# Reordering of GpSimd norm work in the expert phase, and spreading the last batch's second-layer preparation over more loop trips in halves

A Trainium2 kernel in raw Bass, reviewed for correctness before it was run.

## The reference

~~~python
import numpy as np
import jax
import jax.numpy as jnp
def _softmax(x, axis=-1):
    return jax.nn.softmax(x, axis=axis)
def _gelu(x):
    return jax.nn.gelu(x, approximate=True)
def _silu(x):
    return jax.nn.silu(x)
def _sigmoid(x):
    return jax.nn.sigmoid(x)
def _layernorm(x, axis=-1, eps=1e-05):
    m = jnp.mean(x, axis=axis, keepdims=True)
    v = jnp.var(x, axis=axis, keepdims=True)
    return (x - m) / jnp.sqrt(v + eps)
def _scatter_add(tgt, idx, src, axis=0):
    return tgt.at[idx].add(src)
def _segment_sum(src, seg, n):
    return jax.ops.segment_sum(src, seg, n)
kernel_name = 'mk_adaln_d2_jaxref_r8_e86b7f'
def setup_inputs(seed: int=0):
    np.random.seed(seed)
    _w = jnp.asarray
    def _L0_attn_setup():
        import jax, jax.numpy as jnp
        import numpy as np
        B, N = (2, 256)
        H, R = (8, 64)
        IN_DIM, OUT_DIM = (64, 64)
        D = IN_DIM + OUT_DIM
        INIT = 1.0
        key = jax.random.key(seed)
        k1, k2, k3, k4 = jax.random.split(key, 4)
        x = jax.random.normal(k1, (B, N, D), dtype=jnp.float32)
        Wq = jax.random.normal(k2, (H * R, D), dtype=jnp.float32) * (INIT / np.sqrt(H * R * D))
        Wk = jax.random.normal(k3, (H * R, D), dtype=jnp.float32) * (INIT / np.sqrt(H * R * D))
        Wv = jax.random.normal(k4, (H * D, D), dtype=jnp.float32) * (INIT / np.sqrt(H * D * D))
        Wk = Wk.at[:, -1].set(0.0)
        rows = np.arange(1, H + 1) * D - 1
        Wv = Wv.at[rows, :IN_DIM].set(0.0)
        return {'x': x, 'Wq': Wq, 'Wk': Wk, 'Wv': Wv}
    _L0_attn_in = _L0_attn_setup()
    def _L0_ffn_setup():
        import jax, jax.numpy as jnp
        import numpy as np
        H = 8
        KD = 128
        TOPK = 8
        NUM_KEYS = 32
        N_EXPERTS = NUM_KEYS * NUM_KEYS
        N_DIM = 128
        BN_EPS = 1e-05
        def gelu_new(x):
            c = jnp.sqrt(jnp.asarray(2.0 / jnp.pi, x.dtype))
            return 0.5 * x * (1.0 + jnp.tanh(c * (x + 0.044715 * x * x * x)))
        key = jax.random.key(seed)
        ks = jax.random.split(key, 5)
        b, s = (2, 128)
        x = jax.random.normal(ks[0], (b, s, N_DIM), dtype=jnp.float32)
        w_q = jax.random.normal(ks[1], (N_DIM, 2 * H * KD), dtype=jnp.float32) * 0.02
        bn_gamma = jnp.ones((2 * H * KD,), dtype=jnp.float32)
        bn_beta = jnp.zeros((2 * H * KD,), dtype=jnp.float32)
        keys = jax.random.normal(ks[2], (H, NUM_KEYS, 2, KD), dtype=jnp.float32) * 0.02
        down_embed = jax.random.normal(ks[3], (N_EXPERTS, N_DIM), dtype=jnp.float32) * 0.02
        up_embed = jax.random.normal(ks[4], (N_EXPERTS, N_DIM), dtype=jnp.float32) * 0.02
        return {'x': x, 'w_q': w_q, 'bn_gamma': bn_gamma, 'bn_beta': bn_beta, 'keys': keys, 'down_embed': down_embed, 'up_embed': up_embed}
    _L0_ffn_in = _L0_ffn_setup()
    _L0_c = _w((lambda *s: np.random.randn(*s).astype(np.float32) * 0.05)(8, 128))
    _L0_wmod = _w((lambda *s: np.random.randn(*s).astype(np.float32) * 0.05)(128, 6 * 128) * 128 ** (-0.5))
    def _L1_attn_setup():
        import jax, jax.numpy as jnp
        import numpy as np
        EPS = 1e-12
        key = jax.random.key(seed)
        k1, k2 = jax.random.split(key)
        b, n, d = (4, 512, 128)
        x = jax.random.normal(k1, (b, n, d), dtype=jnp.float32)
        W_qkva = jax.random.normal(k2, (3 * d, d), dtype=jnp.float32) * 0.02
        gamma = jnp.ones((d,), dtype=jnp.float32)
        return {'x': x, 'W_qkva': W_qkva, 'gamma': gamma}
    _L1_attn_in = _L1_attn_setup()
    def _L1_ffn_setup():
        import jax, jax.numpy as jnp
        import numpy as np
        DIM = 128
        def _reference_tuple_inner(x, W_r, W_k, W_v, mu_r, mu_k):
            B, T, C = x.shape
            x_prev = jnp.concatenate([jnp.zeros((B, 1, C), x.dtype), x[:, :-1, :]], axis=1)
            xr = mu_r * x + (1.0 - mu_r) * x_prev
            xk = mu_k * x + (1.0 - mu_k) * x_prev
            r = jax.nn.sigmoid(jnp.einsum('btc,dc->btd', xr, W_r))
            k = jnp.einsum('btc,dc->btd', xk, W_k)
            k_act = jnp.square(jax.nn.relu(k))
            out = r * jnp.einsum('btc,dc->btd', k_act, W_v)
            new_state = x[:, -1, :]
            return (out, new_state)
        key = jax.random.key(seed)
        ks = jax.random.split(key, 6)
        B, T, C = (8, 256, DIM)
        x = jax.random.normal(ks[0], (B, T, C), dtype=jnp.float32)
        s = 1.0 / np.sqrt(C)
        W_r = jax.random.uniform(ks[1], (C, C), jnp.float32, -s, s)
        W_k = jax.random.uniform(ks[2], (C, C), jnp.float32, -s, s)
        W_v = jax.random.uniform(ks[3], (C, C), jnp.float32, -s, s)
        mu_r = jax.random.uniform(ks[4], (C,), jnp.float32)
        mu_k = jax.random.uniform(ks[5], (C,), jnp.float32)
        return {'x': x, 'W_r': W_r, 'W_k': W_k, 'W_v': W_v, 'mu_r': mu_r, 'mu_k': mu_k}
    _L1_ffn_in = _L1_ffn_setup()
    _L1_c = _w((lambda *s: np.random.randn(*s).astype(np.float32) * 0.05)(8, 128))
    _L1_wmod = _w((lambda *s: np.random.randn(*s).astype(np.float32) * 0.05)(128, 6 * 128) * 128 ** (-0.5))
    _d = {'L0_attn_x': _L0_attn_in['x'], 'L0_attn_Wq': _L0_attn_in['Wq'], 'L0_attn_Wk': _L0_attn_in['Wk'], 'L0_attn_Wv': _L0_attn_in['Wv'], 'L0_ffn_w_q': _L0_ffn_in['w_q'], 'L0_ffn_bn_gamma': _L0_ffn_in['bn_gamma'], 'L0_ffn_bn_beta': _L0_ffn_in['bn_beta'], 'L0_ffn_keys': _L0_ffn_in['keys'], 'L0_ffn_down_embed': _L0_ffn_in['down_embed'], 'L0_ffn_up_embed': _L0_ffn_in['up_embed'], 'L0_c': _L0_c, 'L0_wmod': _L0_wmod, 'L1_attn_W_qkva': _L1_attn_in['W_qkva'], 'L1_attn_gamma': _L1_attn_in['gamma'], 'L1_ffn_W_r': _L1_ffn_in['W_r'], 'L1_ffn_W_k': _L1_ffn_in['W_k'], 'L1_ffn_W_v': _L1_ffn_in['W_v'], 'L1_ffn_mu_r': _L1_ffn_in['mu_r'], 'L1_ffn_mu_k': _L1_ffn_in['mu_k'], 'L1_c': _L1_c, 'L1_wmod': _L1_wmod}
    _x0 = _d['L0_attn_x']
    _d['L0_attn_x'] = jax.random.normal(jax.random.fold_in(jax.random.key(seed), 1), (8, 1024, 128), dtype=_x0.dtype)
    del _x0
    return _d
def reference(L0_attn_x, L0_attn_Wq, L0_attn_Wk, L0_attn_Wv, L0_ffn_w_q, L0_ffn_bn_gamma, L0_ffn_bn_beta, L0_ffn_keys, L0_ffn_down_embed, L0_ffn_up_embed, L0_c, L0_wmod, L1_attn_W_qkva, L1_attn_gamma, L1_ffn_W_r, L1_ffn_W_k, L1_ffn_W_v, L1_ffn_mu_r, L1_ffn_mu_k, L1_c, L1_wmod):
    def _L0_attn_ref(x, Wq, Wk, Wv):
        import jax, jax.numpy as jnp
        import numpy as np
        B, N = (2, 256)
        H, R = (8, 64)
        IN_DIM, OUT_DIM = (64, 64)
        D = IN_DIM + OUT_DIM
        INIT = 1.0
        b, n, d = x.shape
        Q = (x @ Wq.T).reshape(b, n, H, R)
        K = (x @ Wk.T).reshape(b, n, H, R)
        V = (x @ Wv.T).reshape(b, n, H, d)
        attn = jnp.einsum('bnhr,bmhr->bhnm', Q, K)
        attn = jax.nn.softmax(attn, axis=-1)
        out = jnp.einsum('bhnm,bmhd->bnd', attn, V)
        return out
    def _L0_ffn_ref(x, w_q, bn_gamma, bn_beta, keys, down_embed, up_embed):
        import jax, jax.numpy as jnp
        import numpy as np
        H = 8
        KD = 128
        TOPK = 8
        NUM_KEYS = 32
        N_EXPERTS = NUM_KEYS * NUM_KEYS
        N_DIM = 128
        BN_EPS = 1e-05
        def gelu_new(x):
            c = jnp.sqrt(jnp.asarray(2.0 / jnp.pi, x.dtype))
            return 0.5 * x * (1.0 + jnp.tanh(c * (x + 0.044715 * x * x * x)))
        b, n, d = x.shape
        q = jnp.einsum('bnd,de->bne', x, w_q)
        mean = jnp.mean(q, axis=(0, 1))
        var = jnp.var(q, axis=(0, 1))
        q = (q - mean) * jax.lax.rsqrt(var + BN_EPS) * bn_gamma + bn_beta
        q = q.reshape(b, n, 2, H, KD).transpose(2, 0, 1, 3, 4)
        sim = jnp.einsum('pbnhd,hkpd->pbnhk', q, keys)
        sx, ix = jax.lax.top_k(sim[0], TOPK)
        sy, iy = jax.lax.top_k(sim[1], TOPK)
        all_scores = (sx[..., :, None] + sy[..., None, :]).reshape(b, n, H, TOPK * TOPK)
        all_indices = (ix[..., :, None] * NUM_KEYS + iy[..., None, :]).reshape(b, n, H, TOPK * TOPK)
        scores, pk = jax.lax.top_k(all_scores, TOPK)
        indices = jnp.take_along_axis(all_indices, pk, axis=-1)
        wd = down_embed[indices]
        wu = up_embed[indices]
        h = jnp.einsum('bnd,bnhkd->bnhk', x, wd)
        h = gelu_new(h)
        h = jax.nn.softmax(scores, axis=-1) * h
        out = jnp.einsum('bnhk,bnhkd->bnd', h, wu)
        return out
    def _L1_attn_ref(x, W_qkva, gamma):
        import jax, jax.numpy as jnp
        import numpy as np
        EPS = 1e-12
        d = gamma.shape[0]
        scale = d ** 0.5
        norm = jnp.maximum(jnp.linalg.norm(x, axis=-1, keepdims=True), EPS)
        xn = x / norm * scale * gamma
        h = jnp.einsum('bnd,ed->bne', xn, W_qkva)
        q, kv, a = jnp.split(h, 3, axis=-1)
        a = jax.nn.sigmoid(a)
        def binop(e_i, e_j):
            a_i, kv_i = e_i
            a_j, kv_j = e_j
            return (a_j * a_i, a_j * kv_i + kv_j)
        _, y = jax.lax.associative_scan(binop, (a, kv), axis=1)
        return q * y
    def _L1_ffn_ref(x, W_r, W_k, W_v, mu_r, mu_k):
        import jax, jax.numpy as jnp
        import numpy as np
        DIM = 128
        def _reference_tuple_inner(x, W_r, W_k, W_v, mu_r, mu_k):
            B, T, C = x.shape
            x_prev = jnp.concatenate([jnp.zeros((B, 1, C), x.dtype), x[:, :-1, :]], axis=1)
            xr = mu_r * x + (1.0 - mu_r) * x_prev
            xk = mu_k * x + (1.0 - mu_k) * x_prev
            r = jax.nn.sigmoid(jnp.einsum('btc,dc->btd', xr, W_r))
            k = jnp.einsum('btc,dc->btd', xk, W_k)
            k_act = jnp.square(jax.nn.relu(k))
            out = r * jnp.einsum('btc,dc->btd', k_act, W_v)
            new_state = x[:, -1, :]
            return (out, new_state)
        return _reference_tuple_inner(x, W_r, W_k, W_v, mu_r, mu_k)[0]
    x = L0_attn_x
    mod = (_silu(L0_c) @ L0_wmod).reshape(L0_c.shape[0], 6, 1, -1)
    sa, ca, ga, sb, cb, gb = (mod[:, 0], mod[:, 1], mod[:, 2], mod[:, 3], mod[:, 4], mod[:, 5])
    ga = (2 * (ga >= 0) - 1) * jnp.maximum(jnp.abs(ga), 0.25)
    gb = (2 * (gb >= 0) - 1) * jnp.maximum(jnp.abs(gb), 0.25)
    h = _layernorm(x, axis=-1) * (1 + ca) + sa
    x = x + ga * _L0_attn_ref(h, L0_attn_Wq, L0_attn_Wk, L0_attn_Wv)
    h = _layernorm(x, axis=-1) * (1 + cb) + sb
    x = x + gb * _L0_ffn_ref(h, L0_ffn_w_q, L0_ffn_bn_gamma, L0_ffn_bn_beta, L0_ffn_keys, L0_ffn_down_embed, L0_ffn_up_embed)
    mod = (_silu(L1_c) @ L1_wmod).reshape(L1_c.shape[0], 6, 1, -1)
    sa, ca, ga, sb, cb, gb = (mod[:, 0], mod[:, 1], mod[:, 2], mod[:, 3], mod[:, 4], mod[:, 5])
    ga = (2 * (ga >= 0) - 1) * jnp.maximum(jnp.abs(ga), 0.25)
    gb = (2 * (gb >= 0) - 1) * jnp.maximum(jnp.abs(gb), 0.25)
    h = _layernorm(x, axis=-1) * (1 + ca) + sa
    x = x + ga * _L1_attn_ref(h, L1_attn_W_qkva, L1_attn_gamma)
    h = _layernorm(x, axis=-1) * (1 + cb) + sb
    x = x + gb * _L1_ffn_ref(h, L1_ffn_W_r, L1_ffn_W_k, L1_ffn_W_v, L1_ffn_mu_r, L1_ffn_mu_k)
    return x
_drawn_inputs = setup_inputs
def setup_inputs(seed=0):
    import zlib
    import numpy as np
    out = dict(_drawn_inputs(seed))
    spreads = {'L0_ffn_bn_gamma': (1.0, 0.6), 'L0_ffn_bn_beta': (0.0, 0.8), 'L1_attn_gamma': (1.0, 0.6)}
    factors = {'L0_attn_Wq': 8.0,
     'L0_attn_Wk': 8.0,
     'L0_attn_Wv': 8.0,
     'L0_ffn_w_q': 8.0,
     'L0_ffn_keys': 8.0,
     'L0_ffn_down_embed': 8.0,
     'L0_ffn_up_embed': 8.0,
     'L0_c': 8.0,
     'L0_wmod': 8.0,
     'L1_attn_W_qkva': 3.322,
     'L1_ffn_W_r': 8.0,
     'L1_ffn_W_k': 2.98,
     'L1_ffn_W_v': 2.753,
     'L1_ffn_mu_r': 8.0,
     'L1_ffn_mu_k': 4.644}
    for name, (base, spread) in spreads.items():
        noise = np.random.default_rng([zlib.crc32(name.encode()), seed]).standard_normal(out[name].shape)
        drawn = base * np.exp(spread * noise) if base else spread * noise
        out[name] = jnp.asarray(drawn.astype(out[name].dtype))
    for name, factor in factors.items():
        out[name] = (out[name] * factor).astype(out[name].dtype)
    return out
~~~

## The kernel before

This version passed the check below.

Parts that the change does not touch are left out, as marked.

~~~python
from contextlib import ExitStack
import concourse.bass as bass
from concourse import mybir
P = 128
B, N, D = 8, 1024, 128
TB = N // P
TT = B * TB
H, R = 8, 64
G = 16
NK, TOPK = 32, 8
LAG, DEEP = 5, 8
ROW_STEPS = (4, 5, 6, 7, 8, 9, 11, 12)
OUT_0, OUT_1, WEIGHTS, MAXIMA = 2, 9, 13, 14
LOW_LAG = 2
LN_EPS, BN_EPS, NORM_EPS = 1e-5, 1e-5, 1e-12
HALF = N // 2
ROOT_D = float(D) ** 0.5
ALU = mybir.AluOpType
ACT = mybir.ActivationFunctionType
AX = mybir.AxisListType
F32 = mybir.dt.float32
F32R = mybir.dt.float32r
# ... lines 23 to 42 left out
def build_attention(nc, x_dram, cT, wmod, w_qk, wv, xt, last_gate, ones, ident, ident_dram, half_neg, bank2, ring, obank, x_scratch, spare, wmod_sb, tile_sum, scales, table_loads):
    with ExitStack() as ctx:
        def sb(name, shape, dt=F32):
            return ctx.enter_context(nc.sbuf_tensor(name, shape, dt))
        def sem(name):
            return ctx.enter_context(nc.semaphore(name))
# ... lines 49 to 140 left out
        def iteration_uses(b, h):
# ... lines 142 to 144 left out
            for s in range(2 * TB):
                if s in ROW_STEPS and more:
                    found += [("a", g + 1, ROW_STEPS.index(s), k) for k in range(2)]
                if s in (OUT_0, OUT_1) and g > 0:
                    found += [("o", g - 1, int(s == OUT_1))]
                if s == WEIGHTS and more:
                    found += [("w", g + 1)]
# ... lines 152 to 227 left out
        def _(pool):
# ... lines 229 to 242 left out
            def half_root(half):
                pool.wait_ge(var_ready, 2 * B + half)
                four = slice(4 * half, 4 * half + 4)
                nc.gpsimd.tensor_tensor(rstd[:, four], var[:, four], half_neg[:, 0:4], ALU.pow).then_inc(rstd_ready, 1)
            def bias_terms():
                pool.wait_ge(table_loaded, 16 * len(table_loads))
# ... lines 249 to 379 left out
        def _(dve):
# ... lines 381 to 400 left out
            def first_norm(link, n, b):
                if n < 2:
                    link(moments_of(b, n))
                elif n == 2:
                    variance(link)
                else:
# ... lines 407 to 411 left out
            def second_norm(link, n, b):
                half = n % 2
                four = slice(4 * half, 4 * half + 4)
                tiles = slice(b * TB + 4 * half, b * TB + 4 * half + 4)
                if n < 2:
# ... lines 417 to 419 left out
                    link(moments_of(b, n))
                elif n == 2:
                    variance(link)
                elif n < 5:
                    if n == 3:
                        dve.wait_ge(rstd_ready, 2 * b + 2 + (b < B - 1))
                    link(normed(b, n - 3, centred))
                elif n < 7:
                    four = slice(4 * (n - 5), 4 * (n - 5) + 4)
                    link(nc.vector.tensor_tensor(centred[:, four], centred[:, four], spread(mod[:, 2, b], 1, 4), ALU.mult))
                else:
                    four = slice(4 * (n - 7), 4 * (n - 7) + 4)
                    tiles = slice(b * TB + 4 * (n - 7), b * TB + 4 * (n - 7) + 4)
                    if n == 7:
                        dve.wait_ge(x_stored, 16 * b + 16)
                    nc.vector.tensor_tensor(xt[:, tiles], centred[:, four], spread(mod[:, 1, b], 1, 4), ALU.add).then_inc(h2_ready, 1)
            def tile_sums(link, b):
                dve.wait_ge(h2_ready, 2 * b + 2)
# ... lines 438 to 441 left out
            def last_moments(link, half):
                four = slice(4 * half, 4 * half + 4)
                dve.wait_ge(o_read, 6 * (B * H - 1) + 3 * half + 4)
                dve.wait_ge(ring_o_read, 2 * (B * H - 1) + half + 2)
# ... lines 446 to 448 left out
                link(last)
                nc.vector.tensor_scalar(var[:, four], mean_var[:, four, 1], LN_EPS, None, ALU.add).then_inc(var_ready, 1)
            def last_norm(link, half):
                four = slice(4 * half, 4 * half + 4)
                tiles = slice((B - 1) * TB + 4 * half, (B - 1) * TB + 4 * half + 4)
                dve.wait_ge(rstd_ready, 2 * B + half)
                link(normed(B - 1, half, centred))
                link(nc.vector.tensor_tensor(centred[:, four], centred[:, four], spread(mod[:, 2, B - 1], 1, 4), ALU.mult))
                dve.wait_ge(last_stored[half], 16)
                nc.vector.tensor_tensor(xt[:, tiles], centred[:, four], spread(mod[:, 1, B - 1], 1, 4), ALU.add).then_inc(h2_ready, 1)
            def gated_values(b, part):
                two = slice(2 * part, 2 * part + 2)
# ... lines 461 to 537 left out
            def body(b, first, last):
                for h in range(H):
                    g, more = b * H + h, not (last and h == H - 1)
                    for s in range(2 * TB):
# ... lines 542 to 547 left out
                        if s in (OUT_0, OUT_1) and g:
                            gather_output(link, b - (h == 0), (h - 1) % H, int(s == OUT_1))
                        if s == MAXIMA and h == H - 2 and not last:
                            fine_h(b + 1)
# ... lines 552 to 604 left out
        def _(pe):
# ... lines 606 to 684 left out
            def body(b, first, last):
                for h in range(H):
                    more = not (last and h == H - 1)
                    for s in range(2 * TB):
# ... lines 689 to 694 left out
                        if s in (OUT_0, OUT_1) and b * H + h:
                            outputs(b, h - 1, int(s == OUT_1))
                        if s == WEIGHTS and more:
                            weights_of(b, h + 1)
# ... lines 699 to 739 left out
def build_product_key_table(nc, a, h2, ones, half_neg, banks, bank2, w_eff, sim_bias, three_ones, neg_mean, tile_sum, spare, wmod_sb, scales,
                            expert_loads, count, low_iota, high_iota, early_iota, late_iota):
    ntok = TT * P
    HG = G // 2
    with ExitStack() as ctx:
        def sb(name, shape, dt=F32):
            return ctx.enter_context(nc.sbuf_tensor(name, shape, dt))
        def sem(name):
            return ctx.enter_context(nc.semaphore(name))
# ... lines 749 to 865 left out
PAIRS = TT // 2
STEPS_HOTS = 1
SHARE = 32
CODES = 3 * SHARE + 1
OWN = 64
PARTS = (P - OWN) // SHARE
BLOCKS = PARTS * SHARE // 4
BETWEEN = ((0, 3), (0, 7), (1, 1), (1, 3), (1, 5), (1, 7))
GELU_AT, SUMS_AT, NEXT_AT = (4, 6), 12, 12
SLOTS = 20
W_SCALE = 32768.0
def build_experts(nc, x2, x_scratch, hc, ident, ones, banks, wide, w_eff, sim_bias, three_ones, neg_mean, low_iota, high_iota, early_iota, late_iota, downT, up, hot_rule, gate0, half_neg, later_loads, lead):
    with ExitStack() as ctx:
        def sb(name, shape, dt=F32):
            return ctx.enter_context(nc.sbuf_tensor(name, shape, dt))
        def sem(name):
            return ctx.enter_context(nc.semaphore(name))
# ... lines 883 to 909 left out
        codes = sb("codes", [CODES, PARTS, P], F16)
        c1, c1_dram, wmod1, wmod1_dram, mod_cols, shift_rows, scale_rows, spare_a, spare_b = lead
        silu_rows = spare_a
        scratch = spare_b
# ... lines 914 to 962 left out
        parts_ready = sem("ex_parts")
        hots_ready = sem("ex_hots")
        g_full = sem("ex_g_full")
        g_ready = sem("ex_g_ready")
# ... lines 967 to 982 left out
        def _(act):
# ... lines 984 to 995 left out
            def float_ids(u):
                if not (isinstance(u, int) and u == 0):
                    act.wait_ge(slots_ready, 6 * u)
                act.wait_ge(found, u + 1)
# ... lines 1000 to 1004 left out
            def split_ids(u):
                act.wait_ge(split_ready, u + 1)
                if not (isinstance(u, int) and u == 0):
                    act.wait_ge(code_ready, 2 * PARTS * u)
                nc.scalar.activation(to_turn[:, 0:2, :], chosen_u[:, 1:3, :], ACT.Copy).then_inc(cast_done, 1)
# ... lines 1010 to 1023 left out
            def lows(u, begin, end):
                for j in range(begin, end):
                    if j == 0 and not (isinstance(u, int) and u == 0):
                        act.wait_ge(w_full, 4 * u)
                    act.wait_ge(lows_full, BLOCKS * u + j + 1)
# ... lines 1029 to 1041 left out
            def modulation_rows():
                for n in range(2):
                    act.wait_ge(mod_full, n + 1)
                    both = wide[n][:].rearrange("p (b j d) -> p b j d", b=4, j=2)
                    nc.scalar.activation(shift_rows[:, 4 * n:4 * n + 4, :], both[:, :, 0, :], ACT.Copy).then_inc(mod_read, 1)
                    nc.scalar.activation(scale_rows[:, 4 * n:4 * n + 4, :], both[:, :, 1, :], ACT.Copy, bias=ROOT_D, scale=ROOT_D).then_inc(mod_read, 1)
                act.wait_ge(mod_full, 3)
                nc.scalar.activation(mod_cols[:].rearrange("p j b -> p (j b)"), turn_bank[:, 0:4 * B], ACT.Copy).then_inc(mod_read, 1)
# ... lines 1050 to 1075 left out
            def unit_of(u):
                float_ids(u + 1)
                exponentials(u + 1)
                if not (isinstance(u, int) and u < 2):
                    length_sums(u - 2)
                if not (isinstance(u, int) and u < 1):
                    means(u - 1)
                if not (isinstance(u, int) and u < 3):
                    unit_rows(u - 3)
                if not (isinstance(u, int) and u < 1):
                    square_sums(u - 1)
                centred(u + 2)
# ... lines 1088 to 1128 left out
        def _(dve):
# ... lines 1130 to 1187 left out
            def one_hots(u, base):
                link = Chain(dve, steps, base)
                dve.wait_ge(ids_ready, 2 * u + 1)
                nc.vector.tensor_tensor(low_hot[:, 0:OWN].rearrange("p t (m j) -> p t m j", j=2), spread(ids[:, 0, 0:OWN], 2, P // 2),
                                        spread(low_iota[:].rearrange("p (m j) -> p m j", j=2), 1, OWN), ALU.is_equal).then_inc(hots_ready, 1)
                dve.wait_ge(ids_ready, 2 * u + 2)
                nc.vector.tensor_tensor(high_hot[:].rearrange("p t (m j) -> p t m j", j=2), spread(ids[:, 1], 2, 4),
# ... lines 1195 to 1198 left out
                for part in range(2):
                    last = nc.vector.tensor_tensor(value_hot[:, :, part, :].rearrange("p t (m j) -> p t m j", j=2),
                                                   high_hot[:].rearrange("p t (m j) -> p t m j", j=2), spread(parts[:, part], 2, 4), ALU.mult)
                last.then_inc(hots_ready, 1)
                return link.n
            def weigh(u):
# ... lines 1205 to 1229 left out
        def _(pe):
            def turn_h(u):
                if not (isinstance(u, int) and u == 0):
                    pe.wait_ge(hT_ready, u)
                for q in range(2):
                    src = hc[:, 2 * u + q, :] if isinstance(u, int) else hc_stage[:, q, :]
                    mm = nc.tensor.transpose(h_bank[:, q * P:(q + 1) * P], src, ident[:])
                mm.then_inc(turned_h, 1)
            def similarities(u, q):
                if q == 0:
                    pe.wait_ge(hcT_ready, u + 1)
                    if not (isinstance(u, int) and u == 0):
                        pe.wait_ge(sims_read, 2 * u)
                nc.tensor.matmul(sim_bank[q][:], hcT[:, q * P:(q + 1) * P], w_eff[:], start=True, stop=False)
                nc.tensor.matmul(sim_bank[q][:], three_ones[:], sim_bias[:], start=False, stop=True).then_inc(sims_full, 1)
            def low_square(u, j):
                if j < 2:
                    later = isinstance(u, int) and u == PAIRS - 1
                    pe.wait_ge(sims_read, 2 * u + (2 if later else 4))
                if j >= 2:
                    pe.wait_ge(lows_read, BLOCKS * u + j - 1)
                elif not (isinstance(u, int) and u == 0):
                    pe.wait_ge(lows_read, BLOCKS * u)
                part, at = j // (SHARE // 4), j % (SHARE // 4)
# ... lines 1254 to 1256 left out
            def activations(u):
                pe.wait_ge(hT_ready, u + 1)
                if not (isinstance(u, int) and u == 0):
                    pe.wait_ge(z_ready, 4 * u)
                for e in range(8):
# ... lines 1262 to 1277 left out
            def turn(u):
                pe.wait_ge(weights_ready, u + 1)
                pe.wait_ge(cast_done, 2 * u + 1)
                if not (isinstance(u, int) and u == 0):
                    pe.wait_ge(out_read, u)
                if isinstance(u, int) and u == 0:
                    pe.wait_ge(ident_ready, 1)
                for s in range(4):
                    mm = nc.tensor.matmul(turn_bank[:, s * P:(s + 1) * P], to_turn[:, s, :], ident_h[:], start=True, stop=True)
                mm.then_inc(turned, 1)
            def expert_weights(u):
                pe.wait_ge(hots_ready, 2 * u + 2)
                pe.wait_ge(g_ready, 2 * u + 2)
                for t in range(P):
# ... lines 1292 to 1302 left out
            def combine(u):
                pe.wait_ge(z_ready, 4 * u + 4)
                if not (isinstance(u, int) and u == PAIRS - 1):
                    pe.wait_ge(parts_ready, 2 * u + 4)
                else:
                    pe.wait_ge(out_read, u + 1)
                pe.wait_ge(gated_ready, u + 1)
                more = not (isinstance(u, int) and u == PAIRS - 1)
                for q in range(2):
                    nc.tensor.matmul(turn_bank[:, q * D:(q + 1) * D], ident[:], x2[:, 2 * u + q, :], start=True, stop=False)
# ... lines 1313 to 1345 left out
        def _(pool):
# ... lines 1347 to 1379 left out
            def rows_of_codes(u):
                pool.wait_ge(cast_done, 2 * u + 2)
                for part in range(PARTS):
                    if not (isinstance(u, int) and u == 0):
                        pool.wait_ge(lows_full, BLOCKS * u - BLOCKS + (part + 1) * (SHARE // 4))
                    nc.gpsimd.sem_inc(turns, 1)
# ... lines 1386 to 1390 left out
                    pool.wait_ge(code_ready, 2 * PARTS * u + 2 * part + 2)
            def second_roots(n):
                pool.wait_ge(powers_ready, n)
                nc.gpsimd.sem_inc(turns, 1)
# ... lines 1395 to 1398 left out
                nc.gpsimd.tensor_tensor(roots[:], floored[:], half_neg[:, 0:4], ALU.pow).then_inc(roots_ready, 1)
            def modulated(u, b):
                pool.wait_ge(roots_ready, u + 1)
                nc.gpsimd.sem_inc(turns, 1)
                nc.gpsimd.tensor_tensor(scratch[:, 6:8], x2[:, bass.ds(2 * u, 2), :], spread(neg_mu[:], 2, D), ALU.add).then_inc(scaled_ready, 1)
                pool.wait_ge(scaled_ready, 3 * u + 1)
                nc.gpsimd.sem_inc(turns, 1)
                nc.gpsimd.tensor_tensor(scratch[:, 6:8], scratch[:, 6:8], spread(roots[:, 0:2], 2, D), ALU.mult).then_inc(scaled_ready, 1)
                scale, shift = [spread(t[:, bass.ds(b, 1), :].rearrange("p o d -> p (o d)"), 1, 2) for t in (scale_rows, shift_rows)]
                pool.wait_ge(scaled_ready, 3 * u + 2)
                nc.gpsimd.sem_inc(turns, 1)
                nc.gpsimd.tensor_tensor(scratch[:, 6:8], scratch[:, 6:8], scale, ALU.mult).then_inc(scaled_ready, 1)
                pool.wait_ge(scaled_ready, 3 * u + 3)
                nc.gpsimd.sem_inc(turns, 1)
                nc.gpsimd.tensor_tensor(hc[:, bass.ds(2 * u, 2), :], scratch[:, 6:8], shift, ALU.add).then_inc(h_ready, 1)
            nc.gpsimd.memset(codes[:], 1.0).then_inc(codes_made, 1)
            nc.gpsimd.memset(powers[:], 1.0).then_inc(codes_made, 1)
            nc.gpsimd.memset(floors[:, 0:2], D * LN_EPS).then_inc(codes_made, 1)
            nc.gpsimd.memset(floors[:, 2:4], NORM_EPS * NORM_EPS).then_inc(codes_made, 1)
            pool.wait_ge(codes_made, 4)
            gate_up(0)
            stage(1)
            candidates(0)
            less_best(0)
            slots(0)
            rows_of_codes(0)
            candidates(1)
            less_best(1)
            slots(1)
            stage(2)
            rows_of_codes(1)
            def batch_of_units(b):
                for i in range(4):
                    u = 4 * b + 1 + i
                    candidates(u + 1)
                    if i == 3:
                        pool.wait_ge(out_full, 4 * b + 4)
                        gate_up(b + 1)
                    if not (isinstance(b, int) and i == 0):
                        second_roots(u - 1)
                        modulated(u - 2, b - 1 if i == 0 else b)
                    less_best(u + 1)
                    slots(u + 1)
                    stage(u + 2)
                    rows_of_codes(u + 1)
            batch_of_units(0)
            with pool.Fori(1, B - 1) as b:
                batch_of_units(b)
            candidates(PAIRS - 2)
            second_roots(PAIRS - 4)
            modulated(PAIRS - 5, B - 2)
            less_best(PAIRS - 2)
            slots(PAIRS - 2)
            rows_of_codes(PAIRS - 2)
            candidates(PAIRS - 1)
            second_roots(PAIRS - 3)
            less_best(PAIRS - 1)
            slots(PAIRS - 1)
            rows_of_codes(PAIRS - 1)
def build_second_layer(nc, x2, units, w_qkva, w_rkv, cols, mod_cols, shift_rows, scale_rows, ident, half_neg, ring, obank, wide, out):
    with ExitStack() as ctx:
        def sb(name, shape, dt=F32):
            return ctx.enter_context(nc.sbuf_tensor(name, shape, dt))
        def sem(name):
            return ctx.enter_context(nc.semaphore(name))
        gate_tmp = sb("l1_gate_tmp", [P, 2, 2, B])
        gamma_s = sb("l1_gamma", [P, 1])
        mu_rest = sb("l1_mu_rest", [P, 2])
        now_cols = sb("l1_now_cols", [P, 2, 2, B])
        prev_cols = sb("l1_prev_cols", [P, 2, 2, B])
# ... lines 1469 to 1487 left out
        steps = sem("l1_steps")
        last_steps = sem("l1_last_steps")
        turned = sem("l1_turned")
        xnT_ready = sem("l1_xnT")
# ... lines 1492 to 1517 left out
            return slice(k * HALF, (k + 1) * HALF)
        def some(b, k):
            return slice(b * TB + 4 * k, b * TB + 4 * k + 4)
        gate_a, mix_shift, mix_scale, gate_b = range(4)
        of_r, of_k, of_v = range(3)
        def gate(j, b):
            return mod_cols[:, j, b:b + 1]
        @block.sync
        def _(sp):
            for b in range(B):
                for k in range(2):
                    sp.wait_ge(x_ready, 2 * b + k + 1)
                    sp.dma_start(out[:, some(b, k), :], x2[:, some(b, k), :]).then_inc(stored, 16)
            sp.wait_ge(stored, 32 * B)
        @block.gpsimd
        def _(pool):
            def second_rstd(b):
                pool.wait_ge(var2_ready, b + 1)
                nc.gpsimd.tensor_tensor(rstd[:, 1], var[:, 1], half_neg[:, 0:TB], ALU.pow).then_inc(rstd2_ready, 1)
            def mix(b, k, j, shares, ready):
                pool.wait_ge(shares_ready, 8 * b + 4 * k + shares)
                nc.gpsimd.tensor_tensor(mix_now[:, j, half(k)], mix_now[:, j, half(k)], mix_prev[:, j, half(k)], ALU.add).then_inc(ready, 1)
            pool.wait_ge(last_steps, 1)
            nc.gpsimd.tensor_tensor(rstd[:, 0], var[:, 0], half_neg[:, 0:TB], ALU.pow).then_inc(last_steps, 1)
            for b in range(-1, B):
                if b >= 0:
                    for k in range(2):
                        mix(b, k, of_k, 2, xk_ready)
                        mix(b, k, of_r, 4, xr_ready)
                if b + 1 < B:
                    second_rstd(b + 1)
                if b == 1:
                    pool.wait_ge(last_steps, 7)
                    nc.gpsimd.tensor_tensor(r_norm[:], floored[:], half_neg[:, 0:TB], ALU.pow).then_inc(last_steps, 1)
        @block.scalar
        def _(act):
            def last_normed():
                act.wait_ge(last_steps, 3)
                for t in range(TB):
                    made = nc.scalar.activation(h[:, t], x2[:, (B - 1) * TB + t], ACT.Identity, bias=shift[:, t:t + 1], scale=rstd[:, 0, t:t + 1])
                made.then_inc(last_steps, 1)
            def last_squares():
                act.wait_ge(last_steps, 5)
                for t in range(TB):
                    made = nc.scalar.activation(units[:, (B - 1) * TB + t], h[:, t], ACT.Square, accum_out=squares[:, t:t + 1])
                made.then_inc(last_steps, 1)
            def last_units():
                act.wait_ge(last_steps, 8)
                for t in range(TB):
                    made = nc.scalar.activation(units[:, (B - 1) * TB + t], h[:, t], ACT.Copy, scale=r_norm[:, t:t + 1])
                made.then_inc(last_steps, 1)
            def turned_units(b, k):
                act.wait_ge(turned, 2 * b + k + 1)
                nc.scalar.activation(xnT[:, half(k)], ring[k][:], ACT.Copy, scale=gamma_s[:]).then_inc(xnT_ready, 1)
            def decays(b, k):
                act.wait_ge(a_full, 2 * b + k + 1)
                nc.scalar.activation(decay[:, half(k)], ring[k][:], ACT.Sigmoid).then_inc(decay_ready, 1)
            def shares(b, k, j):
                if j == of_k:
                    act.wait_ge(mix_turned, 2 * b + k + 1)
                nc.scalar.activation(mix_now[:, j, half(k)], obank[k][:], ACT.Identity,
                                     bias=now_cols[:, j, 0, b:b + 1], scale=now_cols[:, j, 1, b:b + 1]).then_inc(shares_ready, 1)
                nc.scalar.activation(mix_prev[:, j, 1 + k * HALF:1 + (k + 1) * HALF], obank[k][:], ACT.Identity,
                                     bias=prev_cols[:, j, 0, b:b + 1], scale=prev_cols[:, j, 1, b:b + 1]).then_inc(shares_ready, 1)
            def gates(b, k):
                act.wait_ge(k_full, 2 * b + k + 1)
                nc.scalar.activation(kact[:, half(k)], obank[0][:], ACT.Relu).then_inc(relu_ready, 1)
                act.wait_ge(relu_ready, 2 * b + k + 1)
                nc.scalar.activation(kact[:, half(k)], kact[:, half(k)], ACT.Square).then_inc(kact_ready, 1)
                act.wait_ge(r_full, 2 * b + k + 1)
                nc.scalar.activation(rgate[:, half(k)], obank[1][:], ACT.Sigmoid).then_inc(rgate_ready, 1)
            act.wait_ge(consts_ready, 1)
            for b in range(-1, B + 1):
                scanning, back, mixing = b + 1 < B, 0 <= b < B, b > 0
                if mixing:
                    gates(b - 1, 0)
                    gates(b - 1, 1)
                if scanning:
                    turned_units(b + 1, 0)
                    decays(b + 1, 0)
                    turned_units(b + 1, 1)
                if b == 0:
                    act.wait_ge(consts_ready, 2)
                if back:
                    shares(b, 0, of_k)
                if scanning:
                    decays(b + 1, 1)
                if back:
                    shares(b, 0, of_r)
                    shares(b, 1, of_k)
                    shares(b, 1, of_r)
                if b == -1:
                    last_normed()
                if b == 1:
                    last_squares()
                if b == 2:
                    last_units()
        @block.vector
        def _(dve):
            link = Chain(dve, steps, 0)
            def moments_of(which, b, t0, t1):
                for t in range(t0, t1):
                    last = nc.vector.bn_stats(moments[:, which, t], x2[:, b * TB + t])
                return last
            def variance_of(which, ready):
                for t in range(TB):
                    last = nc.vector.bn_aggr(mean_var[:, which, t], moments[:, which, t])
                link(last)
                nc.vector.tensor_scalar(var[:, which], mean_var[:, which, :, 1], LN_EPS, None, ALU.add).then_inc(ready, 1)
            def last_shift():
                dve.wait_ge(last_steps, 2)
                nc.vector.scalar_tensor_tensor(shift[:], mean_var[:, 0, :, 0], -1.0, rstd[:, 0], ALU.mult, ALU.mult).then_inc(last_steps, 1)
            def last_modulated():
                dve.wait_ge(last_steps, 4)
                link(nc.vector.scalar_tensor_tensor(h[:], spread(scale_rows[:, B - 1], 1, TB), 1.0 / ROOT_D, h[:], ALU.mult, ALU.mult))
                nc.vector.tensor_tensor(h[:], h[:], spread(shift_rows[:, B - 1], 1, TB), ALU.add).then_inc(last_steps, 1)
            def last_floor():
                dve.wait_ge(last_steps, 6)
                nc.vector.tensor_scalar(floored[:], squares[:], NORM_EPS * NORM_EPS, None, ALU.max).then_inc(last_steps, 1)
            def scan(b, k):
                dve.wait_ge(decay_ready, 2 * b + k + 1)
                dve.wait_ge(kv_full, 2 * b + k + 1)
                link(nc.vector.tensor_tensor_scan(scanned[:, half(k)], decay[:, half(k)], wide[1][:, half(k)], 0.0 if k == 0 else scanned[:, HALF - 1:HALF], ALU.mult, ALU.add))
            def gated_scan(b, k):
                dve.wait_ge(q_full, 2 * b + k + 1)
                nc.vector.scalar_tensor_tensor(y[:, half(k)], scanned[:, half(k)], gate(gate_a, b), wide[0][:, half(k)], ALU.mult, ALU.mult).then_inc(y_ready, 1)
            def add_scanned(b, k):
                dve.wait_ge(y_back, 2 * b + k + 1)
                nc.vector.tensor_tensor(x2[:, some(b, k)], x2[:, some(b, k)], ring[k][:].rearrange("p (t d) -> p t d", t=4), ALU.add).then_inc(x_scanned, 1)
            def second_moments(b, k):
                dve.wait_ge(x_scanned, 2 * b + k + 1)
                last = moments_of(1, b, 4 * k, 4 * k + 4)
                if k:
                    link(last)
            def mix_normed(b, k):
                if k == 0:
                    dve.wait_ge(rstd2_ready, b + 1)
                if b:
                    dve.wait_ge(mix_turned, 2 * b - 1 + k)
                for t in range(4 * k, 4 * k + 4):
                    made = nc.vector.tensor_scalar(mixed[:, t], x2[:, b * TB + t], mean_var[:, 1, t, 0:1], rstd[:, 1, t:t + 1], ALU.subtract, ALU.mult)
                made.then_inc(mixed_ready, 1)
            def gated(b, k):
                dve.wait_ge(v_full, 2 * b + k + 1)
                nc.vector.scalar_tensor_tensor(rgate[:, half(k)], rgate[:, half(k)], gate(gate_b, b), obank[k][:], ALU.mult, ALU.mult).then_inc(rv_ready, 1)
            def add_mixed(b, k):
                dve.wait_ge(rv_back, 2 * b + k + 1)
                nc.vector.tensor_tensor(x2[:, some(b, k)], x2[:, some(b, k)], obank[k][:].rearrange("p (t d) -> p t d", t=4), ALU.add).then_inc(x_ready, 1)
            def mixing_cols():
                link(nc.vector.tensor_scalar(mod_cols[:, mix_scale], mod_cols[:, mix_scale], 1.0, None, ALU.add))
                gates = mod_cols[:, 0:4:3]
                link(nc.vector.tensor_scalar(gate_tmp[:, 0], gates, 0.0, 2.0, ALU.is_ge, ALU.mult))
                link(nc.vector.scalar_tensor_tensor(gate_tmp[:, 1], gates, -1.0, gates, ALU.mult, ALU.max))
                link(nc.vector.tensor_scalar(gate_tmp[:, 1], gate_tmp[:, 1], 0.25, None, ALU.max))
                link(nc.vector.scalar_tensor_tensor(gates, gate_tmp[:, 0], -1.0, gate_tmp[:, 1], ALU.add, ALU.mult))
                link(nc.vector.tensor_scalar(mu_rest[:], cols[:, 1:3], -1.0, 1.0, ALU.mult, ALU.add))
                nc.vector.memset(mix_prev[:, :, 0:1], 0.0)
                for j in (of_r, of_k):
                    nc.vector.tensor_scalar(now_cols[:, j], mod_cols[:, mix_shift:mix_scale + 1], cols[:, 1 + j:2 + j], None, ALU.mult)
                    last = nc.vector.tensor_scalar(prev_cols[:, j], mod_cols[:, mix_shift:mix_scale + 1], mu_rest[:, j:j + 1], None, ALU.mult)
                last.then_inc(consts_ready, 1)
            nc.vector.tensor_scalar(gamma_s[:], cols[:, 0:1], ROOT_D, None, ALU.mult).then_inc(consts_ready, 1)
            mixing_cols()
            link(moments_of(0, B - 1, 0, TB))
            variance_of(0, last_steps)
            for b in range(-1, B + 1):
                scanning, back, mixing = b + 1 < B, 0 <= b < B, b > 0
                if b == 2:
                    last_floor()
                if mixing:
                    gated(b - 1, 0)
                if back:
                    mix_normed(b, 0)
                if mixing:
                    gated(b - 1, 1)
                    add_mixed(b - 1, 0)
                if scanning:
                    scan(b + 1, 0)
                if back:
                    mix_normed(b, 1)
                if scanning:
                    gated_scan(b + 1, 0)
                if mixing:
                    add_mixed(b - 1, 1)
                if scanning:
                    scan(b + 1, 1)
                    add_scanned(b + 1, 0)
                    gated_scan(b + 1, 1)
                    second_moments(b + 1, 0)
                    add_scanned(b + 1, 1)
                    second_moments(b + 1, 1)
                    variance_of(1, var2_ready)
                if b == -1:
                    last_shift()
                if b == 0:
                    last_modulated()
        @block.tensor
        def _(pe):
            def turn(bank, src):
                for i in range(4):
                    mm = nc.tensor.transpose(bank[:, i * P:(i + 1) * P], src(i), ident[:])
                return mm
            def turn_units(b, k):
                if b == B - 1 and k == 0:
                    pe.wait_ge(last_steps, 9)
                if b:
                    pe.wait_ge(x_scanned, 2 * b - 1 + k)
                turn(ring[k], lambda i: units[:, b * TB + 4 * k + i]).then_inc(turned, 1)
            def qkva_product(j, bank, full):
                def product(b, k):
                    pe.wait_ge(xnT_ready, 2 * b + k + 1)
                    if b and j < 2:
                        pe.wait_ge(y_ready, 2 * b - 1 + k)
                    nc.tensor.matmul(bank(k), w_qkva[:, j * D:(j + 1) * D], xnT[:, half(k)], start=True, stop=True).then_inc(full, 1)
                return product
            a_product = qkva_product(2, lambda k: ring[k][:], a_full)
            kv_product = qkva_product(1, lambda k: wide[1][:, half(k)], kv_full)
            q_product = qkva_product(0, lambda k: wide[0][:, half(k)], q_full)
            def turn_y(b, k):
                pe.wait_ge(y_ready, 2 * b + k + 1)
                pe.wait_ge(decay_ready, 2 * b + k + 1)
                turn(ring[k], lambda i: y[:, (4 * k + i) * P:(4 * k + i + 1) * P]).then_inc(y_back, 1)
            def turn_mixed(b, k):
                pe.wait_ge(mixed_ready, 2 * b + k + 1)
                if b:
                    pe.wait_ge(x_ready, 2 * b - 1 + k)
                turn(obank[k], lambda i: mixed[:, 4 * k + i]).then_inc(mix_turned, 1)
            def k_product(b, k):
                pe.wait_ge(xk_ready, 2 * b + k + 1)
                if k:
                    pe.wait_ge(relu_ready, 2 * b + 1)
                else:
                    pe.wait_ge(shares_ready, 8 * b + 4)
                nc.tensor.matmul(obank[0][:], w_rkv[:, of_k], mix_now[:, of_k, half(k)], start=True, stop=True).then_inc(k_full, 1)
            def r_product(b, k):
                pe.wait_ge(xr_ready, 2 * b + k + 1)
# ... lines 1754 to 1801 left out
def build(nc, args, out):
    with ExitStack() as ctx:
        def sb(name, shape, dt=F32):
            return ctx.enter_context(nc.sbuf_tensor(name, shape, dt))
        bank2 = [ctx.enter_context(nc.psum_tensor(f"bank2_{i}", [P, N], F32)) for i in range(2)]
        ring = [ctx.enter_context(nc.psum_tensor(f"ring{i}", [P, 512], F32)) for i in range(2)]
        obank = [ctx.enter_context(nc.psum_tensor(f"obank{i}", [P, 512], F32)) for i in range(2)]
# ... lines 1809 to 1833 left out
        mod_cols = sb("l1_mod_cols", [P, 4, B])
        shift_rows, scale_rows = spare[0], spare[1]
        later_loads = [(w_qkva, args["w_qkva"]), (w_rkv, args["w_rkv"]), (cols, args["cols"])]
        lead = (c1, args["c1"], wmod1, args["wmod1"], mod_cols, shift_rows, scale_rows, spare[2], spare[3])
        with ExitStack() as experts:
            def ex(name, shape, dt=F32):
                return experts.enter_context(nc.sbuf_tensor(name, shape, dt))
# ... lines 1841 to 1850 left out
            build_experts(nc, x2, out, xt, ident, ones, banks, bank2, w_eff, sim_bias, three_ones, neg_mean, low_iota, high_iota, early_iota, late_iota, downT, up, hot_rule,
                          gate0, half_neg, later_loads, lead)
        build_second_layer(nc, x2, xt, w_qkva, w_rkv, cols, mod_cols, shift_rows, scale_rows, ident, half_neg, ring, obank, bank2, out)
def lay_hot_rule(np):
    m, same = np.arange(P), np.eye(SHARE)[:, :, None]
# ... lines 1856 to 1861 left out
def kernel(**inputs):
# ... lines 1863 to 1891 left out
    for name, v in lay.items():
        v = np.ascontiguousarray(v)
        arrays[f"in_{name}"] = v
        args[name] = nc.dram_tensor(f"in_{name}", v.shape, mybir.dt.from_np(v.dtype), kind="ExternalInput").ap()
    out = nc.dram_tensor("out_x", (128, 64, 128), mybir.dt.float32, kind="ExternalOutput").ap()
# ... lines 1897 to 1900 left out
~~~

## The change

In the expert phase, the fourth unit of each batch now does its second-norm roots and modulation before `candidates(u + 1)` and the `gate_up` wait, once the one-hots of unit `u` are built. The GpSimd engine then has useful work while it would otherwise wait. In the second layer, normalising, modulating, squaring and scaling batch `B - 1` are each cut into halves of four tiles and placed in successive trips. No single trip of ScalarE or VectorE then carries a whole batch of extra work, and the `last_steps` thresholds are renumbered to match.

~~~diff
--- before.py
+++ after.py
@@ -1429,13 +1429,17 @@
             rows_of_codes(1)
             def batch_of_units(b):
                 for i in range(4):
                     u = 4 * b + 1 + i
+                    if i == 3:
+                        pool.wait_ge(hots_ready, 2 * u + 2)
+                        second_roots(u - 1)
+                        modulated(u - 2, b)
                     candidates(u + 1)
                     if i == 3:
                         pool.wait_ge(out_full, 4 * b + 4)
                         gate_up(b + 1)
-                    if not (isinstance(b, int) and i == 0):
+                    elif not (isinstance(b, int) and i == 0):
                         second_roots(u - 1)
                         modulated(u - 2, b - 1 if i == 0 else b)
                     less_best(u + 1)
                     slots(u + 1)
@@ -1545,26 +1549,26 @@
                         mix(b, k, of_k, 2, xk_ready)
                         mix(b, k, of_r, 4, xr_ready)
                 if b + 1 < B:
                     second_rstd(b + 1)
-                if b == 1:
-                    pool.wait_ge(last_steps, 7)
+                if b == 2:
+                    pool.wait_ge(last_steps, 10)
                     nc.gpsimd.tensor_tensor(r_norm[:], floored[:], half_neg[:, 0:TB], ALU.pow).then_inc(last_steps, 1)
         @block.scalar
         def _(act):
-            def last_normed():
+            def last_normed(k):
                 act.wait_ge(last_steps, 3)
-                for t in range(TB):
+                for t in range(4 * k, 4 * k + 4):
                     made = nc.scalar.activation(h[:, t], x2[:, (B - 1) * TB + t], ACT.Identity, bias=shift[:, t:t + 1], scale=rstd[:, 0, t:t + 1])
                 made.then_inc(last_steps, 1)
-            def last_squares():
-                act.wait_ge(last_steps, 5)
-                for t in range(TB):
+            def last_squares(k):
+                act.wait_ge(last_steps, 6 + k)
+                for t in range(4 * k, 4 * k + 4):
                     made = nc.scalar.activation(units[:, (B - 1) * TB + t], h[:, t], ACT.Square, accum_out=squares[:, t:t + 1])
                 made.then_inc(last_steps, 1)
-            def last_units():
-                act.wait_ge(last_steps, 8)
-                for t in range(TB):
+            def last_units(k):
+                act.wait_ge(last_steps, 11)
+                for t in range(4 * k, 4 * k + 4):
                     made = nc.scalar.activation(units[:, (B - 1) * TB + t], h[:, t], ACT.Copy, scale=r_norm[:, t:t + 1])
                 made.then_inc(last_steps, 1)
             def turned_units(b, k):
                 act.wait_ge(turned, 2 * b + k + 1)
@@ -1605,14 +1609,14 @@
                 if back:
                     shares(b, 0, of_r)
                     shares(b, 1, of_k)
                     shares(b, 1, of_r)
-                if b == -1:
-                    last_normed()
-                if b == 1:
-                    last_squares()
-                if b == 2:
-                    last_units()
+                if b in (-1, 0):
+                    last_normed(b + 1)
+                if b in (1, 2):
+                    last_squares(b - 1)
+                if b in (3, 4):
+                    last_units(b - 3)
         @block.vector
         def _(dve):
             link = Chain(dve, steps, 0)
             def moments_of(which, b, t0, t1):
@@ -1626,14 +1630,15 @@
                 nc.vector.tensor_scalar(var[:, which], mean_var[:, which, :, 1], LN_EPS, None, ALU.add).then_inc(ready, 1)
             def last_shift():
                 dve.wait_ge(last_steps, 2)
                 nc.vector.scalar_tensor_tensor(shift[:], mean_var[:, 0, :, 0], -1.0, rstd[:, 0], ALU.mult, ALU.mult).then_inc(last_steps, 1)
-            def last_modulated():
-                dve.wait_ge(last_steps, 4)
-                link(nc.vector.scalar_tensor_tensor(h[:], spread(scale_rows[:, B - 1], 1, TB), 1.0 / ROOT_D, h[:], ALU.mult, ALU.mult))
-                nc.vector.tensor_tensor(h[:], h[:], spread(shift_rows[:, B - 1], 1, TB), ALU.add).then_inc(last_steps, 1)
+            def last_modulated(k):
+                four = h[:, 4 * k:4 * k + 4]
+                dve.wait_ge(last_steps, 5)
+                link(nc.vector.scalar_tensor_tensor(four, spread(scale_rows[:, B - 1], 1, 4), 1.0 / ROOT_D, four, ALU.mult, ALU.mult))
+                nc.vector.tensor_tensor(four, four, spread(shift_rows[:, B - 1], 1, 4), ALU.add).then_inc(last_steps, 1)
             def last_floor():
-                dve.wait_ge(last_steps, 6)
+                dve.wait_ge(last_steps, 9)
                 nc.vector.tensor_scalar(floored[:], squares[:], NORM_EPS * NORM_EPS, None, ALU.max).then_inc(last_steps, 1)
             def scan(b, k):
                 dve.wait_ge(decay_ready, 2 * b + k + 1)
                 dve.wait_ge(kv_full, 2 * b + k + 1)
@@ -1681,9 +1686,9 @@
             link(moments_of(0, B - 1, 0, TB))
             variance_of(0, last_steps)
             for b in range(-1, B + 1):
                 scanning, back, mixing = b + 1 < B, 0 <= b < B, b > 0
-                if b == 2:
+                if b == 3:
                     last_floor()
                 if mixing:
                     gated(b - 1, 0)
                 if back:
@@ -1708,19 +1713,19 @@
                     second_moments(b + 1, 1)
                     variance_of(1, var2_ready)
                 if b == -1:
                     last_shift()
-                if b == 0:
-                    last_modulated()
+                if b in (1, 2):
+                    last_modulated(b - 1)
         @block.tensor
         def _(pe):
             def turn(bank, src):
                 for i in range(4):
                     mm = nc.tensor.transpose(bank[:, i * P:(i + 1) * P], src(i), ident[:])
                 return mm
             def turn_units(b, k):
                 if b == B - 1 and k == 0:
-                    pe.wait_ge(last_steps, 9)
+                    pe.wait_ge(last_steps, 13)
                 if b:
                     pe.wait_ge(x_scanned, 2 * b - 1 + k)
                 turn(ring[k], lambda i: units[:, b * TB + 4 * k + i]).then_inc(turned, 1)
             def qkva_product(j, bank, full):
~~~

## The check

The check is the build for the chip, then a run in the instruction-level simulator with its race detector on. The run must end, and the outputs must be finite and agree with the reference within bounds. The ways it can end:

A. it passes
B. a data race: two accesses to the same memory (SBUF, PSUM or DRAM) that nothing orders, a PSUM bank conflict among them
C. a semaphore race: a wait that different increments can meet, or an increment or clear that is not ordered with a wait and can change what the wait sees
D. deadlock or hang: instructions wait on each other for ever, whether the build finds the cycle, the simulator stops, or the run times out
E. NaN or inf turns up in an output or on the way
F. wrong values: finite, but they differ from the reference by more than the check allows
G. a read of memory that was never written or still holds another tile's data, or an access out of bounds
H. the build refuses the kernel: no space, an operand or instruction that the hardware rules do not allow, or a check of the builder such as low-precision accumulation
I. the chip stops the program with an error

## The review, before the run

**Least trusted: the `last_steps` numbering.** DVE, Pool, ACT and PE share this semaphore. The increments in the new version are:

- 1: DVE `variance_of(0, last_steps)`.
- 2: Pool `rstd[:, 0]`.
- 3: DVE `last_shift`.
- 4 and 5: ACT `last_normed(0)` in trip -1 and `last_normed(1)` in trip 0.
- 6: DVE `last_modulated(0)`, end of trip 1, after `dve.wait_ge(last_steps, 5)`.
- 7: ACT `last_squares(0)`, end of trip 1, after a wait for 6.
- 8 and 9: DVE `last_modulated(1)` and ACT `last_squares(1)`, both at the end of trip 2.

`last_squares(k)` waits with `act.wait_ge(last_steps, 6 + k)`, which is 7 for the second half. That threshold is right only if `last_modulated(1)` supplies the seventh count, but `last_squares(0)` also increments the semaphore. That increment precedes the wait in ACT program order. The first half's own completion therefore meets the wait, and nothing requires `last_modulated(1)` to have run. The needed value was 8.

**Is there another order for that pair?** In trip 2, ACT waits for `k_full` and `r_full` of batch 1, `turned` and `a_full` of batch 3, and `mix_turned` of batch 2. From DVE trip 2 these reach back to work such as `mix_normed(2, 1)` and `add_mixed(1, 1)`. DVE must still do the later `add_scanned`, `second_moments(3, 1)` and `variance_of(1, var2_ready)` before `last_modulated(1)`. PE's `turn_units(4, ...)` consumes `x_scanned` of batch 3 for the following ACT trip. The visible code gives no edge from `last_modulated(1)` to `last_squares(1)`.

ACT thus reads `h[:, 4:8]` as the `Square` input while DVE may still have to rewrite it in place, through `scalar_tensor_tensor` and then `tensor_tensor`. ACT probably arrives first, and `squares[:, 4:8]` then come from unmodulated rows. The later waits do not undo this.

**Data race or semaphore race?** `last_squares(0)` precedes ACT's `gates(1, 0)`. That feeds `kact_ready`, PE's product and `v_full`, which DVE's `gated(1, 0)` awaits before `last_modulated(1)`. So the seventh count is always `last_squares(0)`. The wait at 7 is deterministic but too low, leaving two unordered accesses to `h`. Counts 8 and 9 can swap, but no wait asks for 8. A strict semaphore rule could still object.

**Remaining thresholds.**
- `last_floor` waits for 9, which needs both modulations and both squares. It makes 10.
- Pool waits for 10 and makes 11; `last_units` waits for 11 and makes 12 and 13; PE waits for 13. Safe.
- `last_modulated` waits for 5, so both normalised halves exist. Safe.

**Deadlock in the second layer.** Pool blocks at the end of trip 2 for `last_floor` at the start of DVE trip 3. `second_rstd(2)` and the mixes of batches 1 and 2 are issued before that block, so DVE and ACT can finish trip 2. `last_units` ends in ACT trip 4, well before `turn_units(7, 0)`. No cycle.

**Buffers and shapes.** `spread(..., 1, 4)` matches the four-tile slices. `x2` of batch 7 is not rewritten until its own `add_scanned`. `units` of batch 7 is scratch until `last_units`. `shift` and `rstd[:, 0]` are written once. Safe.

**Expert phase.** At `i == 3`, `second_roots(u - 1)` and `modulated(u - 2, b)` run once, because the later branch became `elif`. Their total increments and batch index are unchanged. `powers_ready`, `roots_ready` and `scaled_ready` still guard their data.

The added `hots_ready >= 2 * u + 2` could stall if DVE needs `candidates(u + 1)` before `one_hots(u)`. Those DVE lines are not shown. PE's `expert_weights(u)` needs the same count, which suggests that the one-hots come early. A small hang risk remains.

**Numerics.** The arithmetic is the same, only split, so no new NaN source appears.

Chances: A 4%, B 66%, C 16%, D 6%, E 1%, F 4%, G 1%, H 1%, I 1%.

Forecast: B.

## The result

The version failed with a data race.

~~~text
RaceCondition: Single-core race (core 0)
WRITE(l1_h) without proper synchronization with prior op READ(l1_h) which is Activation instruction #4153, but this WRITE is only synchronized with Activation instructions through #4148.
Prior Instruction I-31122 : ACT Activation wait:S[l1_last_steps]>=7 out=[dt.float32@xt_set+7680:[[8192, 128], [1, 128]], dt.float32@l1_squares_set+4:[[8, 128], [1, 1]]] in=[dt.float32@l1_h_set+512:[[1024, 128], [1, 128]], 0, 1, 0] func=ActivationFunctionType.Square 
Current Instruction I-31531 : DVE TensorScalarPtr wait:S[l1_last_steps]>=5 out=[dt.float32@l1_h_set+512:[[1024, 128], [1, 512]]] in=[dt.float32@spare1_set+896:[[1024, 128], [0, 4], [1, 128]], 0.08838834764831843, dt.float32@l1_h_set+512:[[1024, 128], [1, 512]]] op0=AluOpType.mult reverse0=False op1=AluOpType.mult reverse1=False apply_transpose=False is_tensor_scalar_addr=False is_scalar_tensor_tensor=True is_tensor_tensor_scan=False negate_second_output=False  update:S[l1_steps]++1
~~~

## The repair

A later version passed the same check. Against the failing version:

~~~diff
--- before.py
+++ after.py
@@ -1555,19 +1555,19 @@
                     nc.gpsimd.tensor_tensor(r_norm[:], floored[:], half_neg[:, 0:TB], ALU.pow).then_inc(last_steps, 1)
         @block.scalar
         def _(act):
             def last_normed(k):
                 act.wait_ge(last_steps, 3)
                 for t in range(4 * k, 4 * k + 4):
                     made = nc.scalar.activation(h[:, t], x2[:, (B - 1) * TB + t], ACT.Identity, bias=shift[:, t:t + 1], scale=rstd[:, 0, t:t + 1])
                 made.then_inc(last_steps, 1)
             def last_squares(k):
-                act.wait_ge(last_steps, 6 + k)
+                act.wait_ge(last_steps, 6 + 2 * k)
                 for t in range(4 * k, 4 * k + 4):
                     made = nc.scalar.activation(units[:, (B - 1) * TB + t], h[:, t], ACT.Square, accum_out=squares[:, t:t + 1])
                 made.then_inc(last_steps, 1)
             def last_units(k):
                 act.wait_ge(last_steps, 11)
                 for t in range(4 * k, 4 * k + 4):
                     made = nc.scalar.activation(units[:, (B - 1) * TB + t], h[:, t], ACT.Copy, scale=r_norm[:, t:t + 1])
                 made.then_inc(last_steps, 1)
             def turned_units(b, k):
@@ -1627,19 +1627,19 @@
                 for t in range(TB):
                     last = nc.vector.bn_aggr(mean_var[:, which, t], moments[:, which, t])
                 link(last)
                 nc.vector.tensor_scalar(var[:, which], mean_var[:, which, :, 1], LN_EPS, None, ALU.add).then_inc(ready, 1)
             def last_shift():
                 dve.wait_ge(last_steps, 2)
                 nc.vector.scalar_tensor_tensor(shift[:], mean_var[:, 0, :, 0], -1.0, rstd[:, 0], ALU.mult, ALU.mult).then_inc(last_steps, 1)
             def last_modulated(k):
                 four = h[:, 4 * k:4 * k + 4]
-                dve.wait_ge(last_steps, 5)
+                dve.wait_ge(last_steps, 5 + 2 * k)
                 link(nc.vector.scalar_tensor_tensor(four, spread(scale_rows[:, B - 1], 1, 4), 1.0 / ROOT_D, four, ALU.mult, ALU.mult))
                 nc.vector.tensor_tensor(four, four, spread(shift_rows[:, B - 1], 1, 4), ALU.add).then_inc(last_steps, 1)
             def last_floor():
                 dve.wait_ge(last_steps, 9)
                 nc.vector.tensor_scalar(floored[:], squares[:], NORM_EPS * NORM_EPS, None, ALU.max).then_inc(last_steps, 1)
             def scan(b, k):
                 dve.wait_ge(decay_ready, 2 * b + k + 1)
                 dve.wait_ge(kv_full, 2 * b + k + 1)
                 link(nc.vector.tensor_tensor_scan(scanned[:, half(k)], decay[:, half(k)], wide[1][:, half(k)], 0.0 if k == 0 else scanned[:, HALF - 1:HALF], ALU.mult, ALU.add))
~~~

## Which parts matter

Each of these was run through the same check:

- only the part of the repair at lines 1564 to 1564 (from `act.wait_ge(last_steps, 6 + k)`) of the failing version: passed the check
- only the part of the repair at lines 1636 to 1636 (from `dve.wait_ge(last_steps, 5)`) of the failing version: failed with a data race, as before

## Why

**The fault.** `last_steps` is one counter that DVE, Pool and ACT all increment. The change cut four of the steps on it into halves. The wait of `last_squares` became `act.wait_ge(last_steps, 6 + k)`, which advances by one per half. Between the two squaring steps, however, the counter has to advance by two: one for `last_squares(0)` and one for `last_modulated(1)`.

The counts up to that place are:

- 1: `variance_of(0, last_steps)` on DVE.
- 2: `rstd[:, 0]` on Pool.
- 3: `last_shift` on DVE.
- 4 and 5: `last_normed(0)` and `last_normed(1)` on ACT.
- 6: `last_modulated(0)` on DVE, end of trip 1.
- One more from `last_squares(0)` on ACT, end of trip 1.
- One more from `last_modulated(1)` on DVE, end of trip 2.

For the second half ACT waits for 7. `last_squares(0)` comes earlier on ACT and itself waits for 6, so its own increment brings the counter to at least 7. The wait can therefore be met without `last_modulated(1)`. On the other side, `last_modulated(1)` waits only for 5, which both `last_normed` halves already supply. Neither step waits for the other, and both touch `h[:, 4:8]`.

**The message.** The read is at `l1_h_set+512`, which is tile 4 of `h`. Its accumulator output is at `l1_squares_set+4`, and its main output at `xt_set+7680` is tile 60, that is 7 * 8 + 4. It is the first `Square` of `last_squares(1)`, waiting for `>=7`. The write covers 512 elements from the same offset and is the `scalar_tensor_tensor` of `last_modulated(1)`, waiting for `>=5`.

The tool lists the read as prior, so ACT went first in that run. It squared rows that had not yet been modulated.

The write is ordered after ACT only through #4148. If the tool counts one number per activation, the four instructions before #4153 are the two `shares(2, 1, ...)` calls, and #4148 is the last of `shares(2, 0, of_r)`. That is the instruction `k_product(2, 0)` awaits through `pe.wait_ge(shares_ready, 8 * b + 4)`, value 20. So the order DVE does have probably comes through PE. The rest of PE's code is left out, so this link is not settled.

**The repair.** `act.wait_ge(last_steps, 6 + 2 * k)` makes the second threshold 8. Only eight increments can come before `last_squares(1)`, because the next one, `last_floor`, waits for 9. Reaching 8 therefore needs every one of them, `last_modulated(1)` included. This is a true producer-to-consumer order, not a silencing of the check, and that line alone passed.

The other line, `dve.wait_ge(last_steps, 5 + 2 * k)`, makes `last_modulated(1)` wait for `last_squares(0)`. Alone it failed with the same race, because both steps are then released by the same value 7. It is not needed for this fault: the two steps work on different halves of `h`. It states on `last_steps` itself that `last_squares(0)` comes before `last_modulated(1)`, an order that `decay_ready` already gave: DVE's `scan(3, 0)` waits for `decays(3, 0)`, which follows `last_squares(0)` on ACT.

**Not involved.** The thresholds 9, 10, 11 and 13 and the reordered Pool work in `batch_of_units` stand unchanged in the version that passed.

**Not settled.** How far the output would have been off is not shown, since the check stopped at the race.

## On a chip

Yes, it could do harm on a chip. By the code, nothing makes the squares of `h[:, 4:8]` wait for the modulation, so `r_norm` for the last four tiles of batch 7 could come from unmodulated or half-rewritten rows and scale `units` wrongly, with finite values and probably no error. The Trainium skill, "Trainium Architecture — The Big Picture", calls unsynchronised concurrent access to the same memory by independent engines a real hazard; no chip run is shown.

## The review in hindsight

The review forecast B and named the exact pair, `last_modulated(1)` writing and `last_squares(1)` reading `h[:, 4:8]`. The deciding step was to list every increment of `last_steps` by engine and then ask whether the increment of `last_squares(0)` could meet the wait `6 + k` for `k = 1`. It also gave the value 8 that the passing repair uses, and its guess that ACT arrives first agrees with the report.

The step "So the seventh count is always `last_squares(0)`" was right. The path it cites, from `kact_ready` through PE's product to `v_full`, runs through PE lines that are left out, but printed lines give the same order: before `last_modulated(1)`, DVE's `scan(3, 0)` waits for `decay_ready` at 7, which ACT's `decays(3, 0)` supplies in trip 2, after `last_squares(0)`. The report agrees, since it has the write ordered after ACT through #4148. That step is also what argued for B over C.

The suspicion about the new `hots_ready` wait was left open for want of the DVE lines. The passing version keeps that wait, which closes it.

## What to carry to other kernels

When a step on a semaphore that several engines increment is split into parts, list all increments again in order and recompute each threshold. The stride between the waits of two parts need not be one: here the second squaring step had to count both its own first half and the second modulation, so two. For each wait, subtract the increments the waiting engine has already made itself, and check that the value left cannot be reached without the intended producer. When two steps on different engines wait for the same value, those waits do not order them against each other: here raising the producer's wait to 7 left the race as it was, and raising the consumer's to 8 removed it.
